# A change to a kernel

A Trainium2 kernel in raw Bass. Each change is traced through the code before it is run; then its result is given, and at the end why.

## The inputs

From the reference program:

~~~python
kernel_name = 'mk_flamingo_gated_d2_seqx_r4_a7a548'
~~~

The reference program's inputs, by name, type and shape:

~~~text
x: float32 [16, 256, 256]
ctx_1024: float32 [16, 256, 256]
g_xattn: float32 [2]
g_ffn: float32 [2]
L0_xattn_igate_w: float32 [8, 768]
L0_xattn_igate_b: float32 [8]
L0_xattn_fgate_w: float32 [8, 768]
L0_xattn_fgate_b: float32 [8]
L0_xattn_ln_scale: float32 [256]
L0_ffn_W_fc: float32 [1024, 256]
L0_ffn_b_fc: float32 [1024]
L0_ffn_A_fc: float32 [16, 256]
L0_ffn_B_fc: float32 [1024, 16]
L0_ffn_W_proj: float32 [256, 1024]
L0_ffn_b_proj: float32 [256]
L0_ffn_A_proj: float32 [16, 1024]
L0_ffn_B_proj: float32 [256, 16]
L1_xattn_Wq: float32 [256, 256]
L1_xattn_Wkv: float32 [256, 512]
L1_xattn_Wc: float32 [256, 256]
L1_ffn_router_w: float32 [256, 8]
L1_ffn_router_b: float32 [8]
L1_ffn_w1: float32 [8, 256, 512]
L1_ffn_b1: float32 [8, 512]
L1_ffn_w2: float32 [8, 512, 256]
L1_ffn_b2: float32 [8, 256]
L1_ffn_sw1: float32 [2, 256, 512]
L1_ffn_sb1: float32 [2, 512]
L1_ffn_sw2: float32 [2, 512, 256]
L1_ffn_sb2: float32 [2, 256]
~~~

## The kernel

This version passes the check below. Parts that the changes do not touch are left out, as marked.

~~~python
from contextlib import ExitStack
import numpy as np
import concourse.bass as bass
from concourse import mybir
from concourse.alu_op_type import AluOpType as ALU
F32 = mybir.dt.float32
F32R = mybir.dt.float32r
BF16 = mybir.dt.bfloat16
ACT = mybir.ActivationFunctionType
AX = mybir.AxisListType
RMAX = bass.bass_isa.ReduceOp.max
P = 128
# ... lines 13 to 21 left out
def after(engine, semaphore, value):
    if not isinstance(value, int) or value > 0:
        engine.wait_ge(semaphore, value)
# ... lines 25 to 28 left out
def cleared_semaphores(nc, ctx, prefix):
# ... lines 30 to 32 left out
    def semaphore(name):
# ... lines 34 to 64 left out
    B, S, D, H = 16, 256, 256, 8
    DH = D // H
    J = S // P
    LO = 32
    HALF = P // 2
class FirstInputs:
    def __init__(self, nc, ctx, sem, ctx_in, ctx_t, ln_scale, ln_s, m_dram):
        S, D, H, J = Mlstm.S, Mlstm.D, Mlstm.H, Mlstm.J
        self.ln_s = ln_s
        self.c_raw = ctx.enter_context(nc.sbuf_tensor("a_c_raw0", [P, J, D], F32))
        self.kt = ctx.enter_context(nc.sbuf_tensor("a_kt0", [P, J, S], F32))
# ... lines 76 to 89 left out
        for some, loaded in self.halves():
# ... lines 91 to 103 left out
        for some, loaded in self.halves():
# ... lines 105 to 109 left out
class LoraWeights:
    LATE = 2
    BANKS = 4
    def __init__(self, nc, ctx, w_fc_t, rank):
        self.ctx = ctx
        def sb(name, shape, dt=F32R):
            return ctx.enter_context(nc.sbuf_tensor("b_" + name, shape, dt))
        self.R, self.D, self.FF = rank, 256, w_fc_t.shape[2]
        self.KD, self.KF = self.D // P, self.FF // P
# ... lines 119 to 141 left out
    def hold_banks(self, nc):
        self.banks = self.ctx.enter_context(nc.psum_tensor("b_banks", [P, self.BANKS, 512], F32))
# ... lines 144 to 178 left out
class GateRows:
    HALVES = 2
    LAST = 2
    def __init__(self, nc, ctx, sem, tok_all, ident, m_dram):
        B, S, H, J = Mlstm.B, Mlstm.S, Mlstm.H, Mlstm.J
        def sb(name, shape):
            return ctx.enter_context(nc.sbuf_tensor("ar_" + name, shape, F32))
# ... lines 186 to 200 left out
    def place(self, queue, n, source, placed):
        H, S, LO = Mlstm.H, Mlstm.S, Mlstm.LO
        for at, dst in ((0, self.f), (LO, self.gate_i)):
            for b in range(2):
                row = H * (2 * n + b)
                at_b = Mlstm.HALF * b + at
                queue.dma_start(dst[row:row + H, :], source[at_b:at_b + H, :]).then_inc(placed, 16)
# ... lines 208 to 242 left out
        rows, done = ((self.a, self.a_done), (self.thr, self.thr_done))[i]
# ... lines 244 to 259 left out
    B, S, H, J = Mlstm.B, Mlstm.S, Mlstm.H, Mlstm.J
# ... lines 261 to 264 left out
        sem = cleared_semaphores(nc, ctx, "a_")
        first = FirstInputs(nc, ctx, sem, ctx_in, ctx_t, ln_scale, lora.ln_s, m_dram)
        rows = GateRows(nc, ctx, sem, tok_all, ident, m_dram)
# ... lines 268 to 271 left out
def mlstm_gates(nc, src, x_all, tanh_g, ident, half_neg, ctx_t, gate_w, gate_b, qt_all, rows, lora, first):
    B, S, D, H, J, LO, HALF = Mlstm.B, Mlstm.S, Mlstm.D, Mlstm.H, Mlstm.J, Mlstm.LO, Mlstm.HALF
    T = 2 * J
    TOK = T * P
    STEPS = B // 2
    R, G = lora.R, lora.G
    with ExitStack() as ctx:
        def sb(name, shape, dt=F32):
            return ctx.enter_context(nc.sbuf_tensor("ag_" + name, shape, dt))
        def bank(name, shape):
            return ctx.enter_context(nc.psum_tensor("ag_" + name, shape, F32))
        sem = cleared_semaphores(nc, ctx, "ag_")
# ... lines 284 to 286 left out
        kt = [sb(f"kt{u}", [P, 2, TOK]) for u in range(STEPS)]
# ... lines 288 to 320 left out
        def _(sync):
# ... lines 322 to 325 left out
            def place(n):
                sync.wait_ge(rows_done, n + 1)
                place_rows(sync, n)
# ... lines 329 to 408 left out
        def _(dve):
# ... lines 410 to 447 left out
            def split_down():
# ... lines 449 to 457 left out
                hi, lo = [lora.w2[:, :, D + R * k:D + R * (k + 1)] for k in range(2)]
# ... lines 459 to 534 left out
def mlstm_heads(nc, sem, x_all, tanh_g, ident, half_neg, ctx_in, ctx_t, qt_all, m_dram, tok_all, rows, lora, first):
    B, S, D, H, DH, J = Mlstm.B, Mlstm.S, Mlstm.D, Mlstm.H, Mlstm.DH, Mlstm.J
    SCALE = float(DH) ** -0.5
    W = S + P
    R = 2
# ... lines 540 to 550 left out
    with ExitStack() as ctx:
        def sb(name, shape, dt=F32):
            return ctx.enter_context(nc.sbuf_tensor("a_" + name, shape, dt))
        ln_s = first.ln_s
        c_raw = [first.c_raw, sb("c_raw1", [P, J, D])]
        kt = [first.kt, sb("kt1", [P, J, S])]
# ... lines 557 to 609 left out
        def _(pool):
# ... lines 611 to 626 left out
            def update_x(n):
# ... lines 628 to 630 left out
                for j in range(J):
                    pool.wait_ge(scaled, J * n + j + 1)
                    xs = x_all[:, J * n + j, :]
# ... lines 634 to 700 left out
        def _(dve):
# ... lines 702 to 704 left out
            def weigh(n, h):
                k = n * H + h
                dve.wait_ge(qk_done, k + PAIR)
                dve.wait_ge(decay_done, 2 * (k + PAIR))
                after(dve, cv_done, k + PAIR - CR)
                at, banks = slice(h, h + PAIR), slice(h % QUAD, h % QUAD + PAIR)
                dve.scalar_tensor_tensor(out=c_mat[:, at, :], in0=qk[:, banks, 0:W], scalar=SCALE, in1=decay[:, at, :],
                                         op0=ALU.mult, op1=ALU.mult).then_inc(c_done, PAIR)
# ... lines 713 to 795 left out
        def _(pe):
            def scores(n, c):
                u = n % R
                cols = slice(n * S, (n + 1) * S)
                for i in range(QUAD):
                    after(pe, c_done, n * H + QUAD * (c - 1) + i + 1)
                    rows = slice(DH * i, DH * (i + 1))
                    pe.matmul(qk[:, i, 0:S], kt[u][rows, c, 0:P], qt_all[rows, c, cols], start=True, stop=True)
                for i in range(QUAD):
                    rows = slice(DH * i, DH * (i + 1))
                    pe.matmul(qk[:, i, S:W], kt[u][rows, c, P:S], qt_all[rows, c, n * S + P:(n + 1) * S],
                              start=True, stop=True).then_inc(qk_done, 1)
# ... lines 808 to 868 left out
class AttnInputs:
    J, S, D, H = 2, 256, 256, 16
# ... lines 871 to 874 left out
    Q_PARTS, K_PARTS = ("hi", "hi", "lo"), ("hi", "lo", "hi")
    def __init__(self, nc, ctx, kept, t):
        def sb(name, shape, dt=F32):
            return ctx.enter_context(nc.sbuf_tensor("c_" + name, shape, dt, side="right"))
        J, S, D = self.J, self.S, self.D
# ... lines 880 to 886 left out
        self.q_split = {part: sb(f"q_{part}", [P, 2, S], F32R) for part in ("hi", "lo")}
        self.k_split = {part: sb(f"k_{part}", [P, 2, S], F32R) for part in ("hi", "lo")}
        self.q_placed, self.k_placed, self.minus_placed = [kept.enter_context(nc.semaphore(f"c_{k}_placed0")) for k in ("q", "k", "minus")]
    def place(self, queue, split, parts, part, dst, placed):
        for r in range(self.PARTS):
            for k in range(2):
                if parts[r] == part:
                    row = self.HALF * k + r
                    queue.dma_start(dst[row:row + self.K3 - r:self.PARTS, :, :].bitcast(F32),
                                    split[part][:, k, :].bitcast(F32)).then_inc(placed, 16)
# ... lines 897 to 900 left out
def phase_lora_ffn(nc, x_all, tanh_g, ident, half_neg, passed, lora, attn):
    D, FF, G, WIDE = lora.D, lora.FF, lora.G, lora.WIDE
    T = 4
    TOK = T * P
    CHUNKS = x_all.shape[1] // T
    KD, KF = D // P, FF // P
    HR = 3
    GR = 2
    EARLY = 5
    LAST = T - 1
    HT = lora.late_hn.shape[1]
    with ExitStack() as ctx:
        def sb(name, shape, dt=F32):
            return ctx.enter_context(nc.sbuf_tensor("b_" + name, shape, dt))
        def bank(name, shape):
            return ctx.enter_context(nc.psum_tensor("b_" + name, shape, F32))
        sem = cleared_semaphores(nc, ctx, "b_")
# ... lines 918 to 929 left out
        hid = [lora.banks[:, i, :] for i in range(HR)]
# ... lines 931 to 939 left out
        gelu_hi = sem("gelu_hi")
        gelu_lo = sem("gelu_lo")
        y_done, x_added, x_biased = sem("y_done"), sem("x_added"), sem("x_biased")
# ... lines 943 to 1028 left out
        def _(pool):
# ... lines 1030 to 1034 left out
            def bias_x(n):
                pool.wait_ge(z_done, n * T + T)
                for t in range(T):
                    xs = x_all[:, n * T + t, :]
# ... lines 1039 to 1044 left out
            def late_update():
# ... lines 1046 to 1049 left out
                for t in range(HT):
                    pool.wait_ge(h_scaled, t + 1)
                    xs = x_all[:, CHUNKS * T - HT + t, :]
# ... lines 1053 to 1072 left out
            pool.tensor_scalar(a_rstd[:], a_mv[:, :, 1], LN_EPS, None, ALU.add).then_inc(a_var_eps, 1)
# ... lines 1074 to 1078 left out
        def _(dve):
# ... lines 1080 to 1105 left out
            def split_gelu(n, m):
                dve.wait_ge(gelu_hi, n * KF + m + 1)
# ... lines 1108 to 1110 left out
            def add_x(n, t):
                dve.wait_ge(y_done, n * T + t + 1)
                dve.wait_ge(x_biased, n * T + T)
                xs = x_all[:, n * T + t, :]
                dve.scalar_tensor_tensor(out=xs, in0=y[t][:, 0:D], scalar=lora.scale[:, 1:2], in1=xs,
                                         op0=ALU.mult, op1=ALU.add).then_inc(x_added, 1)
# ... lines 1117 to 1196 left out
            dve.tensor_tensor(attn.k_split["lo"][:], halves(K_BANK), attn.k_split["hi"][:], ALU.subtract).then_inc(a_k_lo_done, 1)
            first_norm(range(attn.J, AT))
            dve.wait_ge(a_q_hi_done, 1)
            dve.scalar_tensor_tensor(out=attn.q_split["lo"][:], in0=halves(Q_BANK), scalar=attn.SCALE, in1=attn.q_split["hi"][:],
                                     op0=ALU.mult, op1=ALU.subtract).then_inc(a_q_lo_done, 1)
# ... lines 1202 to 1217 left out
        def _(pe):
# ... lines 1219 to 1229 left out
            def base(n, m):
                if m >= HR:
                    pe.wait_ge(gelu_hi, n * KF + m + 1 - HR)
                lora.base(pe, hid[m % HR], m)
            def raised(m):
                lora.raised(pe, hid[m % HR], m).then_inc(hid_done, 1)
            def hidden(n, tail):
                for m in range(KF):
                    base(n, m)
                    if m == 0:
                        pe.wait_ge(low_lo_done, n + 1)
                    raised(m)
                    if tail and m == 1:
                        turn_low2(n - 1)
                    if tail and m == 3:
                        close(n - 1)
# ... lines 1246 to 1254 left out
            def outputs(n):
                transpose_z(n + 1, 0)
                pe.wait_ge(gelu_lo, GR + n * KF + EARLY)
                for t in range(T):
                    pe.wait_ge(x_added, n * T + t + 1)
                    for m in range(EARLY):
                        product(t, m)
                transpose_z(n + 1, 1)
                pe.wait_ge(gelu_lo, GR + n * KF + KF)
                for t in range(T):
                    for m in range(EARLY, KF):
                        mm = product(t, m)
                    mm.then_inc(sums_done, 1)
                    if t == 1:
                        lower(n + 1)
# ... lines 1270 to 1275 left out
            def first_keys():
                pe.wait_ge(gelu_hi, CHUNKS * KF - 2)
# ... lines 1278 to 1285 left out
            def first_queries():
                pe.wait_ge(gelu_hi, CHUNKS * KF - 1)
# ... lines 1288 to 1295 left out
            def outputs_last(n):
                first_rows()
                pe.wait_ge(gelu_lo, GR + n * KF + EARLY)
                for t in range(LAST):
                    pe.wait_ge(x_added, n * T + t + 1)
                    for m in range(EARLY):
                        product(t, m)
                    if t == 0:
                        first_keys()
                first_queries()
                pe.wait_ge(gelu_lo, GR + n * KF + KF)
                for t in range(LAST):
                    for m in range(EARLY, KF):
                        mm = product(t, m)
                    mm.then_inc(sums_done, 1)
                pe.wait_ge(x_added, n * T + T)
                for m in range(KF):
                    mm = product(LAST, m)
                    if m == KF // 2:
                        turn_low2(n, range(LAST))
                mm.then_inc(sums_done, 1)
                close(n, range(LAST))
                turn_low2(n, range(LAST, T))
                close(n + 1, range(LAST, T))
            def turn_low2(n, some=range(T)):
                pe.wait_ge(low2_kept, n * T + some.stop)
# ... lines 1322 to 1324 left out
            def close(n, some=range(T)):
                pe.wait_ge(low2_lo_done, n + 1)
                for t in some:
                    pe.matmul(y[t][:, 0:D], low2[:, t * P:(t + 1) * P], up[:, FF:FF + D], start=False, stop=True,
                              skip_group_check=True).then_inc(y_done, 1)
# ... lines 1330 to 1335 left out
class RoutedRows:
    TILES = 4
    EARLY = 3
    E, KD, FF = 8, 2, 512
    def __init__(self, nc, ctx, router_w, w1_in):
        def sb(name, shape, dt=F32R):
            return ctx.enter_context(nc.sbuf_tensor("d_" + name, shape, dt))
# ... lines 1343 to 1347 left out
        self.banks = [ctx.enter_context(nc.psum_tensor(f"d_bank{i}", [P, 512], F32)) for i in range(self.EARLY)]
# ... lines 1349 to 1351 left out
def phase_attention(nc, x_all, ident, half_neg, attn, routed):
    B, S, D, H = 16, 256, 256, 16
    DH = D // H
    J = S // P
    HALF, PARTS, K3, SCALE = attn.HALF, attn.PARTS, attn.K3, attn.SCALE
    PAIRS = H // 2
# ... lines 1358 to 1361 left out
    R = 3
# ... lines 1363 to 1366 left out
    Q_PARTS, K_PARTS = attn.Q_PARTS, attn.K_PARTS
    PLACED = 16 * 2 * PARTS
    with ExitStack() as ctx:
        def sb(name, shape, dt=F32):
            return ctx.enter_context(nc.sbuf_tensor("c_" + name, shape, dt))
        sem = cleared_semaphores(nc, ctx, "c_")
# ... lines 1373 to 1375 left out
        q_split, k_split = attn.q_split, attn.k_split
        va = [sb(f"va{i}", [P, J, H, OSLOT]) for i in range(R)]
        qt = [attn.qt0] + [sb(f"qt{i}", [P, PAIRS, S], F32R) for i in range(1, R)]
        kt = [attn.kt0] + [sb(f"kt{i}", [P, PAIRS, S], F32R) for i in range(1, R)]
# ... lines 1380 to 1386 left out
        def pb(name, shape):
            return ctx.enter_context(nc.psum_tensor("c_" + name, shape, F32))
# ... lines 1389 to 1410 left out
        k_done, k_hi_done, k_lo_done = sem("k_done"), sem("k_hi_done"), sem("k_lo_done")
        v_done, va_done = sem("v_done"), sem("va_done")
        q_placed = [attn.q_placed] + [sem(f"q_placed{i}") for i in range(1, R)]
        k_placed = [attn.k_placed] + [sem(f"k_placed{i}") for i in range(1, R)]
# ... lines 1415 to 1418 left out
        o_turned, rden_done, y_done, y_turned = sem("o_turned"), sem("rden_done"), sem("y_done"), sem("y_turned")
# ... lines 1420 to 1428 left out
        def _(sync):
# ... lines 1430 to 1432 left out
            def place_k(n):
                after(sync, t_done, H * (n - R + 1))
                sync.wait_ge(k_hi_done, n + 1)
                attn.place(sync, k_split, K_PARTS, "hi", kt[n % R], k_placed[n % R])
                sync.wait_ge(k_lo_done, n + 1)
                attn.place(sync, k_split, K_PARTS, "lo", kt[n % R], k_placed[n % R])
            def place_q(n):
                after(sync, t_done, H * (n - R + 1))
                sync.wait_ge(q_hi_done, n + 1)
                attn.place(sync, q_split, Q_PARTS, "hi", qt[n % R], q_placed[n % R])
                sync.wait_ge(q_lo_done, n + 1)
                attn.place(sync, q_split, Q_PARTS, "lo", qt[n % R], q_placed[n % R])
            def place_maxima(n):
                sync.wait_ge(m_row_done, n + 1)
                for k in range(2):
                    row = HALF * k + K3
                    sync.dma_start(qt[n % R][row:row + 2, :, :].bitcast(F32),
                                   m_row[2 * PAIRS * k:2 * PAIRS * (k + 1), :].bitcast(F32)).then_inc(m_placed[n % R], 16)
            load(2)
# ... lines 1452 to 1458 stand in the diff
            for n in range(B):
                if n + 2 < B:
                    place_q(n + 2)
# ... lines 1462 to 1468 left out
                if n + 3 < B:
                    place_k(n + 3)
        @block.gpsimd
        def _(pool):
            def split_context(n):
                after(pool, c_loaded[n % CR], 16 * (n // CR))
                after(pool, v_done, n)
# ... lines 1476 to 1478 left out
            def rstds(n):
                pool.wait_ge(mv_done, J * n + J)
                after(pool, z_done, J * n)
                pool.tensor_scalar(rstd[:], mean_var[:, :, 1], LN_EPS, None, ALU.add).then_inc(var_eps, 1)
# ... lines 1483 to 1501 left out
            pool.tensor_scalar(d_rstd[:], d_mv[:, :, 1], LN_EPS, None, ALU.add).then_inc(d_var_eps, 1)
# ... lines 1503 to 1505 left out
        def _(act):
# ... lines 1507 to 1509 left out
            def split_k(n):
                act.wait_ge(k_done, n + 1)
                if n >= 1:
                    act.wait_ge(k_placed[(n - 1) % R], PLACED * ((n - 1) // R + 1))
                act.activation(k_split["hi"][:], odd_bank(n)[:], ACT.Copy).then_inc(k_hi_done, 1)
            def split_q(n):
# ... lines 1516 to 1518 left out
                act.activation(q_split["hi"][:], even_bank(n)[:], ACT.Copy, scale=SCALE).then_inc(q_hi_done, 1)
            def keep_values(n):
                act.wait_ge(v_done, n + 1)
# ... lines 1522 to 1545 left out
            for done in (q_hi_done, k_hi_done, zt_hi_done):
                act.sem_inc(done, 1)
            act.activation(primed[:], half_neg[:, 0:1], ACT.Exp).then_inc(primed_done, 1)
            split_zt(1)
            act.wait_ge(built, R)
# ... lines 1551 to 1556 stand in the diff
            split_k(2)
            for n in range(B):
                for s in range(PAIRS):
                    exps(n, s)
# ... lines 1561 to 1581 left out
        def _(dve):
# ... lines 1583 to 1598 left out
            def split_k(n):
                dve.wait_ge(k_hi_done, n + 1)
                dve.tensor_tensor(k_split["lo"][:], odd_bank(n)[:], k_split["hi"][:], ALU.subtract).then_inc(k_lo_done, 1)
            def split_q(n):
                dve.wait_ge(q_hi_done, n + 1)
                dve.scalar_tensor_tensor(out=q_split["lo"][:], in0=even_bank(n)[:], scalar=SCALE, in1=q_split["hi"][:],
                                         op0=ALU.mult, op1=ALU.subtract).then_inc(q_lo_done, 1)
            def maxima(n, p):
                for k in range(2):
                    h = n * H + 2 * p + k
                    dve.wait_ge(s_done, h + 1)
                    dve.tensor_reduce(mx[n % 2][:, :, k, p:p + 1], s_ps[h % SB], AX.X, ALU.max).then_inc(max_done, 1)
# ... lines 1611 to 1616 left out
            def divide(n, half):
# ... lines 1618 to 1623 left out
                dve.tensor_tensor(y[:, :, half * P:(half + 1) * P].rearrange("p j (h d) -> p j h d", d=DH), turned[:, :, :, 0:DH],
                                  rden[:, half].unsqueeze(3).to_broadcast([P, J, H // 2, DH]), ALU.mult).then_inc(y_done, 1)
# ... lines 1626 to 1628 left out
            def add_x(n):
                dve.wait_ge(out_done, n + 1)
                xs = x_all[:, J * n:J * n + J, :]
                dve.tensor_tensor(xs, xs, odd_bank(n)[:], ALU.add).then_inc(x_done, 1)
            def routed_stats(some):
                dve.wait_ge(x_done, 2)
                for t in some:
                    dve.bn_stats(d_stats[:, t, :], x_all[:, t, :]).then_inc(d_stats_done, 1)
                for t in some:
                    dve.wait_ge(d_stats_done, t + 1)
                    dve.bn_aggr(d_mv[:, t, :], d_stats[:, t, :]).then_inc(d_mv_done, 1)
            def routed_norm(some):
                dve.wait_ge(d_rstd_done, 1)
                for t in some:
# ... lines 1643 to 1646 left out
                dve.tensor_tensor(routed.zt_lo[r], d_zt_ps[r], routed.zt_hi[r], ALU.subtract).then_inc(d_zt_lo_done, 1)
            for done in (stats_done, mv_done, z_done):
                dve.sem_inc(done, FIRST * J)
            for done in (q_lo_done, k_lo_done, zt_lo_done):
# ... lines 1651 to 1666 stand in the diff
            split_k(2)
            for n in range(B):
                for s in range(PAIRS):
                    if s == 4 and n >= 1:
# ... lines 1671 to 1673 left out
                    n_max, p_max = divmod(n * PAIRS + s + LEAD, PAIRS)
                    if n_max < B:
                        maxima(n_max, p_max)
                        if p_max == PAIRS - 1:
# ... lines 1678 to 1703 left out
        def _(pe):
            def transpose_z(n):
                pe.wait_ge(z_done, J * n + J)
                after(pe, k_lo_done, min(n, 2))
# ... lines 1708 to 1712 left out
            def project_k(n):
                pe.wait_ge(ct_lo_done, n + 1)
                after(pe, va_done, min(n, 2))
                after(pe, y_done, 2 * (n - 3) + 1)
# ... lines 1717 to 1722 left out
            def project_q(n):
                pe.wait_ge(zt_lo_done, n + 1)
                for k in range(2):
                    cols = slice(k * P, (k + 1) * P)
                    for c in range(2):
# ... lines 1728 to 1741 stand in the diff
                    pe.wait_ge(q_placed[u], PLACED * (n // R + 1))
                    pe.wait_ge(k_placed[u], PLACED * (n // R + 1))
                first = n * H + 2 * p
                after(pe, max_done, first + 2 - SB)
                for j in range(J):
                    for k in range(2):
                        rows = slice(HALF * k, HALF * k + K3)
                        mm = pe.matmul(s_ps[(first + k) % SB][:, j, :], qt[u][rows, p, j * P:(j + 1) * P], kt[u][rows, p, :],
                                       start=True, stop=True)
                        if j == J - 1:
                            mm.then_inc(s_done, 1)
            def turn_max(n):
                pe.wait_ge(m_tok_done, n + 1)
                pe.wait_ge(zt_lo_done, min(n + 3, FIRST))
                pe.wait_ge(k_lo_done, min(n + 2, 3))
# ... lines 1757 to 1761 left out
            def shifted_scores(n, p):
# ... lines 1763 to 1769 left out
                for i in range(J):
                    for k in range(2):
                        rows = slice(HALF * k, HALF * k + K_MAX)
                        mm = pe.matmul(t_bank(n, p, k)[:, i, :], kt[u][rows, p, i * P:(i + 1) * P], qt[u][rows, p, :], start=True, stop=True)
# ... lines 1774 to 1787 left out
            def turn_outputs(n, half):
# ... lines 1789 to 1792 left out
                else:
                    pe.wait_ge(y_done, 2 * n + 1)
                    pe.wait_ge(k_lo_done, min(n + 4, B))
# ... lines 1796 to 1799 left out
            def turn_y(n):
                pe.wait_ge(y_done, 2 * n + 2)
# ... lines 1802 to 1832 left out
                    three_passes(pe, routed.banks[m][:, 0:S], (routed.w1_hi[:, c, cols], routed.w1_lo[:, c, cols]),
                                 (routed.zt_hi[0][:, c, :], routed.zt_lo[0][:, c, :]), c == 0, c == routed.KD - 1)
            for done in (q_done, k_done, zt_done):
                pe.sem_inc(done, 1)
# ... lines 1837 to 1852 stand in the diff
            for p in range(LEAD - PAIRS):
                scores(1, p)
            pe.wait_ge(attn.minus_placed, 32)
            pe.wait_ge(minus_placed, 32 * (R - 1))
            for n in range(B):
                for s in range(PAIRS):
                    if n < B - 1 or s == 0:
                        shifted_scores(n, s)
                    if n == B - 1 and s + 1 < PAIRS:
                        shifted_scores(n, s + 1)
                    n_max, p_max = divmod(n * PAIRS + s + LEAD, PAIRS)
                    if n_max < B:
                        scores(n_max, p_max)
# ... lines 1866 to 1869 left out
                    if s == 3 and n + 2 < B:
                        project_v(n + 2)
# ... lines 1872 to 1895 left out
def moe_sizes(x_all, router_w, w2_in):
    class S:
        D, E, NE, FF = 256, router_w.shape[2], w2_in.shape[0], w2_in.shape[2] * P
        TILES = x_all.shape[1]
        T = 2
        TOK = T * P
        CHUNKS = TILES // T
        KD, KF = D // P, FF // P
        TOP = 2
# ... lines 1905 to 1909 left out
def phase_moe(nc, x_all, tanh_g, ident, half_neg, passed, routed, router_w, router_b, w1_in, b1_in, w2_in, b2_in, out):
# ... lines 1911 to 1914 left out
    with ExitStack() as ctx:
        def sb(name, shape, dt=F32):
            return ctx.enter_context(nc.sbuf_tensor("d_" + name, shape, dt))
        sem = cleared_semaphores(nc, ctx, "d_")
        class M:
            prob = sb("prob", [P, S.TILES, S.TOP])
# ... lines 1921 to 1923 left out
            half_tanh = sb("half_tanh", [P, 1])
# ... lines 1925 to 1934 left out
            banks = routed.banks + [ctx.enter_context(nc.psum_tensor(f"d_bank{i}", [P, 512], F32)) for i in range(routed.EARLY, 8)]
# ... lines 1936 to 1966 left out
def moe_route(nc, S, M, ctx, sem_of, x_all, tanh_g, ident, half_neg, routed, w1_in, router_b, b1_in, w2_in, z_rows, zt_kept):
    E, NE, KD, KF, FF, D, T, TOK, TOP = S.E, S.NE, S.KD, S.KF, S.FF, S.D, S.T, S.TOK, S.TOP
    TILES, CHUNKS = S.TILES, S.CHUNKS
    HR, GR = 3, 4
# ... lines 1971 to 1975 left out
    GT = 4 * T
# ... lines 1977 to 1981 left out
    def sb(name, shape, dt=F32):
        return ctx.enter_context(nc.sbuf_tensor("dr_" + name, shape, dt))
    def sem(name):
        return sem_of("r_" + name)
# ... lines 1986 to 2024 left out
    with nc.sbuf_tensor("dr_z", [P, TILES - routed.TILES, D], F32) as z:
# ... lines 2026 to 2039 left out
    hid_done, gelu_hi, gelu_full, gelu_lo = sem("hid_done"), sem("gelu_hi"), sem("gelu_full"), sem("gelu_lo")
    y_done, x_added = sem("y_done"), sem("x_added")
# ... lines 2042 to 2050 left out
    def on_sync(sync):
# ... lines 2052 to 2094 left out
        for half in range(2):
            sync.wait_ge(scattered[half], 16 * TILES * TOP // 2)
# ... lines 2097 to 2100 left out
    def on_gpsimd(pool):
        def rstds(q):
            pool.wait_ge(mv_done, PT * (q + 1))
            pool.tensor_scalar(rstd[q % NR][:], mean_var[q % NR][:, :, 1], LN_EPS, None, ALU.add).then_inc(var_eps, 1)
            pool.wait_ge(var_eps, q + 1)
            pool.tensor_tensor(rstd[q % NR][:], rstd[q % NR][:], half_neg[:, 0:PT], ALU.pow).then_inc(rstd_done, 1)
        def scatter(i):
            group, place = i // GT, i % GT
# ... lines 2109 to 2111 left out
            pool.wait_ge(gelu_hi, KF * (2 * group + 3) + apart)
# ... lines 2113 to 2137 left out
    def on_scalar(act, turn_experts):
# ... lines 2139 to 2145 left out
        def hidden(n, m):
            act.wait_ge(hid_done, n * KF + m + 1)
            after(act, gelu_lo, n * KF + m + 1 - GR)
            if m == 0:
                after(act, y_done, n - 1)
            act.activation(g_full[:, m % GR, :], hid_bank(n, m)[:, 0:TOK], ACT.Gelu, bias=b1[:, E, m:m + 1]).then_inc(gelu_full, 1)
            act.activation(g_hi[n % 2][:, m, :], hid_bank(n, m)[:, 0:TOK], ACT.Gelu, bias=b1[:, E, m:m + 1]).then_inc(gelu_hi, 1)
# ... lines 2153 to 2188 left out
    def on_vector(dve, turn_experts):
# ... lines 2190 to 2207 left out
        def hidden(n, m):
            dve.wait_ge(gelu_hi, n * KF + m + 1)
            dve.wait_ge(gelu_full, n * KF + m + 1)
            dve.tensor_tensor(g_lo[n % 2][:, m, :], g_full[:, m % GR, :], g_hi[n % 2][:, m, :], ALU.subtract).then_inc(gelu_lo, 1)
        def output(n):
            dve.wait_ge(y_done, n + 1)
            xs = x_all[:, T * n:T * (n + 1), :]
            dve.scalar_tensor_tensor(out=xs, in0=y_bank(n, n % 2), scalar=M.half_tanh[:, 0:1], in1=xs, op0=ALU.mult, op1=ALU.add).then_inc(x_added, 1)
# ... lines 2216 to 2228 left out
        def mark(g):
# ... lines 2230 to 2235 left out
            dve.tensor_tensor(both[g % 2][:, 0:GT, :], pick[:, :, 0, :], pick[:, :, 1, :], ALU.add).then_inc(both_done, 1)
# ... lines 2237 to 2287 left out
        def prepare_biases():
            dve.tensor_scalar(M.half_tanh[:], tanh_g[:, 3:4], 1.0 / (NE - E), None, ALU.mult).then_inc(ready, 1)
# ... lines 2290 to 2345 left out
    def on_tensor(pe, turn_experts):
# ... lines 2347 to 2374 left out
        def hidden(n, m):
            if m == 0:
                if n < DIRECT:
                    pe.wait_ge(zt_lo_done, n + 1)
                else:
                    pe.wait_ge(zt_loaded[n % 2], 16 * ((n - DIRECT) // 2 + 1))
            after(pe, gelu_hi, n * KF + m + 1 - HR)
            tokens = (zt_hi[n], zt_lo[n]) if n < DIRECT else (zt_in[n % 2][:, 0], zt_in[n % 2][:, 1])
            multiply(hid_bank(n, m), m, tokens)
# ... lines 2384 to 2389 left out
        def hidden_late(n, u):
            pe.wait_ge(zt_loaded[u], 8 * (n - u) + (16 - 16 * ((DIRECT + 1 - u) // 2)))
            for m in range(KF):
                if isinstance(n, int) and n == MID:
                    if m < HR:
                        pe.wait_ge(gelu_hi, MID * KF - (MID * KF - 1 - m) % HR)
                    else:
                        pe.wait_ge(pos_done, GROUPS - 1)
                else:
                    pe.wait_ge(gelu_hi, KF * n + (m + 1 - KF))
                multiply(M.banks[m], m, (zt_in[u][:, 0], zt_in[u][:, 1]))
        def output(n, u):
# ... lines 2402 to 2417 left out
            mm.then_inc(y_done, 1)
# ... lines 2419 to 2456 left out
    stage.gelu_lo, stage.y_done, stage.x_added, stage.exp_done, stage.den, stage.diff = gelu_lo, y_done, x_added, exp_done, den, diff
    return stage
def moe_experts(nc, S, M, ctx, sem_of, route, ident, passed, w1_in, w2_in, b2_in, z_rows, y_rows, zt_kept):
    E, KD, KF, FF, D, T, TOK = S.E, S.KD, S.KF, S.FF, S.D, S.T, S.TOK
    HR, AHEAD = 4, 2
    ORDER = (("load_w", 3), ("begin", 1), ("split_w", 2), ("load", 4), ("turn_in", 2), ("first", 1), ("second", 0))
    def sem(name):
        return sem_of("e_" + name)
    def one(name, shape, dt=F32):
        return ctx.enter_context(nc.sbuf_tensor(f"de_{name}", shape, dt))
# ... lines 2467 to 2476 left out
    hid = M.banks[0:HR]
# ... lines 2478 to 2486 left out
    hid_done, gelu_full, gelu_hi, gelu_lo = sem("hid_done"), sem("gelu_full"), sem("gelu_hi"), sem("gelu_lo")
    y_done, y_copied = sem("y_done"), sem("y_copied")
# ... lines 2489 to 2513 left out
    def on_sync(sync):
# ... lines 2515 to 2525 left out
        def store(i, u):
            if isinstance(i, int) and i == LAST_TILE - 1:
                sync.wait_ge(hid_done, KF * LAST_TILE)
                for n in (1, 2):
                    load_kept(n)
            if isinstance(i, int) and i == AHEAD:
                sync.dma_start(s1_raw, w1_in[S.NE - 1, :, 0:KD * FF].rearrange("p (c f) -> p c f", c=KD)).then_inc(last_loaded, 16)
                load_kept(0)
            if isinstance(i, int) and i == LAST_TILE - 2:
                sync.wait_ge(last_lo, 1)
                sync.dma_start(s2_raw, w2_in[S.NE - 1]).then_inc(last_loaded, 16)
            sync.wait_ge(y_copied, i + 1)
            sync.dma_start(y_rows[bass.ds(i * TOK, TOK), :].rearrange("(t p) d -> p t d", p=P), ys[u][:]).then_inc(stored[u], 16)
# ... lines 2539 to 2542 left out
    def on_gpsimd(pool):
# ... lines 2544 to 2558 left out
        def share_bias():
            shared = out_bias[:, E, :]
            pool.wait_ge(bias_loaded, 16)
            for e in range(E + 1, S.NE):
                pool.tensor_tensor(shared, shared, out_bias[:, e, :], ALU.add).then_inc(bias_shared, 1)
# ... lines 2564 to 2566 left out
            for e in range(E):
                pool.tensor_tensor(out_bias[:, e, :], out_bias[:, e, :], shared, ALU.add).then_inc(bias_shared, 1)
        pipeline(pool, S.PAIR_TILES, ORDER, {"split_w": split_w, "load": load})
    def on_scalar(act):
# ... lines 2571 to 2573 left out
        def gelu(i, u, m):
            act.wait_ge(hid_done, KF * i + m + 1)
            after(act, gelu_lo, KF * (i - 1) + m + 1)
            if m == 0:
                if prepared(i):
                    act.wait_ge(route.gelu_lo, KF * S.CHUNKS)
                    act.wait_ge(route.y_done, S.CHUNKS - 1 + i)
                after(act, y_done, i - 1)
            act.activation(g_full[:, m, :], hid[m][:, 0:TOK], ACT.Gelu, bias=bias[u][:, m:m + 1]).then_inc(gelu_full, 1)
            act.activation(g_hi[u][:, m, :], hid[m][:, 0:TOK], ACT.Gelu, bias=bias[u][:, m:m + 1]).then_inc(gelu_hi, 1)
# ... lines 2584 to 2594 left out
    def on_vector(dve):
# ... lines 2596 to 2603 left out
        def low_part(i, u, m):
            dve.wait_ge(gelu_hi, KF * i + m + 1)
# ... lines 2606 to 2615 left out
        def second(i, u):
            if isinstance(i, int) and i == LAST_TILE - 2:
                split_last(0, M.s1_lo, s1_raw, M.s1_hi)
            dve.wait_ge(y_done, i + 1)
# ... lines 2620 to 2623 left out
            dve.tensor_tensor(ys[u][:], y_ps[u], out_bias[:, bass.ds(e, 1), :].broadcast_to([P, T, D]), ALU.add).then_inc(y_copied, 1)
# ... lines 2625 to 2627 left out
    def on_tensor(pe):
# ... lines 2629 to 2631 left out
        def hidden(i, u, m):
            after(pe, gelu_hi, KF * (i - 1) + m + 1)
            for c in range(KD):
                cols = slice(FF * c + P * m, FF * c + P * (m + 1))
                mm = three_passes(pe, hid[m][:, 0:TOK], (w_hi[u][:, cols], w_lo[u][:, cols]),
                                  (zt_hi[u][:, c, :], zt_lo[u][:, c, :]), c == 0, c == KD - 1)
            mm.then_inc(hid_done, 1)
        def begin(i, u):
# ... lines 2640 to 2644 left out
            hidden(i, u, 0)
        def first(i, u):
            for m in range(1, KF):
                hidden(i, u, m)
        def second(i, u):
# ... lines 2650 to 2655 left out
            for t in range(T):
                cols = slice(t * P, (t + 1) * P)
                for m in range(KF):
                    hi, lo = [w[:, bass.ds(e, 1), m, :].rearrange("p e f -> p (e f)") for w in (M.w2_hi, M.w2_lo)]
                    mm = three_passes(pe, y_ps[u][:, t, :], (g_hi[u][:, m, cols], g_lo[u][:, m, cols]), (hi, lo), m == 0, m == KF - 1)
            mm.then_inc(y_done, 1)
# ... lines 2662 to 2666 left out
    stage.gelu_lo, stage.y_done, stage.y_copied = gelu_lo, y_done, y_copied
    return stage
def moe_combine(nc, S, M, sem_of, route, experts, x_all, tanh_g, zt_kept, y_rows, out):
    E, NE, KD, KF, FF, D, T, TOK, TOP = S.E, S.NE, S.KD, S.KF, S.FF, S.D, S.T, S.TOK, S.TOP
    CHUNKS = S.CHUNKS
# ... lines 2672 to 2677 stand in the diff
    b1, w1_hi, w1_lo, w2_hi, w2_lo = M.b1, M.s1_hi, M.s1_lo, M.s2_hi, M.s2_lo
    g_full, g_hi, g_lo = M.g_full, M.g_hi, M.g_lo
    rows = [M.w2_lo[:, u].bitcast(F32) for u in range(RR)]
    hid = M.banks[0:HR]
    y = [M.banks[6 + u][:].rearrange("p (t d) -> p t d", t=T) for u in range(2)]
    gathered = [sem(f"gathered{u}") for u in range(RR)]
# ... lines 2684 to 2689 stand in the diff
            sync.wait_ge(kept_loaded[n % 2], 16 * (n // 2))
            if n >= HEAD + 2:
                sync.wait_ge(hid_done, KF * (n - 1))
            sync.dma_start(kept[n].bitcast(F32), zt_kept[n].rearrange("p k t -> p (k t)")).then_inc(kept_loaded[n % 2], 16)
# ... lines 2694 to 2699 stand in the diff
        for n in range(CHUNKS):
            if n + 2 >= HEAD + 2 and n + 2 < CHUNKS:
# ... lines 2702 to 2716 stand in the diff
    def on_scalar(act):
        act.wait_ge(experts.gelu_lo, KF * S.PAIR_TILES)
        act.wait_ge(experts.y_done, S.PAIR_TILES)
        for n in range(CHUNKS):
            for m in range(KF):
                act.wait_ge(hid_done, n * KF + m + 1)
                after(act, gelu_lo, n * KF + m + 1 - GR)
                if m == 0:
                    after(act, y_done, n - 1)
                act.activation(g_full[:, m % GR, :], hid[m % HR][:, 0:TOK], ACT.Gelu, bias=b1[:, NE - 1, m:m + 1]).then_inc(gelu_full, 1)
                act.activation(g_hi[n % 2][:, m, :], hid[m % HR][:, 0:TOK], ACT.Gelu, bias=b1[:, NE - 1, m:m + 1]).then_inc(gelu_hi, 1)
    def on_vector(dve):
        chain = Chain(dve, prob_done, 4)
        chain.begin(0)
        def probabilities():
            second = M.prob[:, :, 1:2].rearrange("p t a -> p (t a)")
            first = M.prob[:, :, 0:1].rearrange("p t a -> p (t a)")
            dve.wait_ge(route.exp_done, 1)
            chain(dve.tensor_scalar(route.diff[:], route.den[:], 1.0, None, ALU.add))
            chain(dve.reciprocal(route.diff[:], route.diff[:]))
            chain(dve.tensor_scalar(first, route.diff[:], tanh_g[:, 3:4], None, ALU.mult))
# ... lines 2738 to 2769 stand in the diff
            for m in range(KF):
                after(pe, gelu_hi, n * KF + m + 1 - HR)
                cols = slice(m * P, (m + 1) * P)
                for c in range(KD):
                    mm = three_passes(pe, hid[m % HR][:, 0:TOK], (w1_hi[:, c, cols], w1_lo[:, c, cols]),
                                      (tokens[:, TOK * c:TOK * (c + 1)], tokens[:, TOK * (KD + c):TOK * (KD + c + 1)]), c == 0, c == KD - 1)
                mm.then_inc(hid_done, 1)
        def outputs(n, u):
            pe.wait_ge(gelu_lo, n * KF + KF)
# ... lines 2779 to 2789 stand in the diff
            hidden(n, n % 2, kept[n])
            if n == 1:
                pe.wait_ge(experts.last_lo, 2)
                pe.wait_ge(experts.y_copied, S.PAIR_TILES)
            outputs(n - 1, (n - 1) % 2)
        loops = (CHUNKS - HEAD) // 2
        for i in range(loops):
            for k in range(2):
                n = 2 * i + (HEAD + k)
                hidden(n, (HEAD + k) % 2, kept[HEAD + k])
                outputs(n - 1, (HEAD + k - 1) % 2)
        for n in range(HEAD + 2 * loops, CHUNKS + 1):
            if n < CHUNKS:
                hidden(n, n % 2, kept[n])
            outputs(n - 1, (n - 1) % 2)
# ... lines 2805 to 2817 left out
def flamingo_kernel(nc, t, out, phases="ABCD"):
    with ExitStack() as ctx:
        x_all = ctx.enter_context(nc.sbuf_tensor("x_all", [P, 32, 256], F32))
# ... lines 2821 to 2883 left out
~~~

## The check

Each version is built for the chip and then run in the instruction-level simulator with its race detector on. The run must end, and the outputs must be finite and agree with the reference within bounds. A version can fail by a data race, a semaphore race, a deadlock, NaN or inf, wrong values, a read of memory that it has not written, or a refusal by the build. The simulator fills memory that was never written with NaN and refuses most reads of bytes that still belong to an earlier tile. The race detector takes semaphore waits and drains, with what follows from them, as order. Queue order serves between TensorE's matmuls and transposes, except in the row-tile case below; on another engine it does not order a compute instruction's write after an earlier compute instruction's read, whatever the distance. It also counts as data races, when nothing orders them, two engines on one PSUM bank and 32-partition quadrant, reads included; two matmuls from different row tiles of one tiling mode into one bank and quadrant; and two Pool instructions in which different Q7 cores both read or both write the same 16 partitions, the cores being counted from each operand's start partition. A wait on an engine's compute instruction covers its earlier compute instructions. Most reads of SBUF or PSUM bytes last written under another tensor's name are refused, padding included.

## Change 1, to the kernel above

~~~diff
--- before.py
+++ after.py
@@ -1452,7 +1452,8 @@
             for i in range(1, R):
                 attn.place_minus(sync, kt[i], minus_placed)
             place_q(1)
-            place_k(1)
+            sync.wait_ge(k_lo_done, 2)
+            attn.place(sync, k_split, K_PARTS, "lo", kt[1], k_placed[1])
             load(3)
             place_maxima(0)
             place_k(2)
@@ -1551,6 +1552,8 @@
             keep_values(0)
             split_q(1)
             split_k(1)
+            act.wait_ge(k_hi_done, 2)
+            attn.place(act, k_split, K_PARTS, "hi", kt[1], k_placed[1])
             keep_values(1)
             split_zt(2)
             max_rows(0)
@@ -1651,16 +1654,15 @@
                 dve.sem_inc(done, 1)
             maxima(0, 0)
             split_zt(1)
-            maxima(0, 1)
-            maxima(0, 2)
+            for p in range(1, 4):
+                maxima(0, p)
             split_q(1)
-            maxima(0, 3)
+            maxima(0, 4)
             split_k(1)
-            maxima(0, 4)
-            maxima(0, 5)
+            for p in range(5, 7):
+                maxima(0, p)
             split_zt(2)
-            for p in range(6, PAIRS):
-                maxima(0, p)
+            maxima(0, 7)
             split_max(0)
             for p in range(LEAD - PAIRS):
                 maxima(1, p)
@@ -1728,14 +1730,15 @@
                         mm = three_passes(pe, even_bank(n)[:, k, :], (w_hi[:, c, cols], w_lo[:, c, cols]),
                                           (zt_hi[:, c, :], zt_lo[:, c, :]), c == 0, c == 1)
                 mm.then_inc(q_done, 1)
-            def project_v(n):
+            def project_v(n, some=range(J)):
                 pe.wait_ge(q_lo_done, n + 1)
-                for j in range(J):
+                for j in some:
                     cols = slice(j * P, (j + 1) * P)
                     for c in range(2):
                         mm = three_passes(pe, even_bank(n)[:, j, :], (ct_hi[:, c, cols], ct_lo[:, c, cols]),
                                           (w_hi[:, c, 2 * D:3 * D], w_lo[:, c, 2 * D:3 * D]), c == 0, c == 1)
-                mm.then_inc(v_done, 1)
+                if some.stop == J:
+                    mm.then_inc(v_done, 1)
             def scores(n, p):
                 u = n % R
                 if p == 0:
@@ -1837,16 +1840,17 @@
             scores(0, 0)
             transpose_z(1)
             scores(0, 1)
-            project_v(0)
+            project_v(0, range(1))
             scores(0, 2)
+            project_v(0, range(1, J))
+            scores(0, 3)
             project_q(1)
-            scores(0, 3)
+            scores(0, 4)
             project_k(1)
-            scores(0, 4)
+            scores(0, 5)
             project_v(1)
-            scores(0, 5)
+            scores(0, 6)
             transpose_z(2)
-            scores(0, 6)
             scores(0, 7)
             project_k(2)
             turn_max(0)
@@ -2672,6 +2676,7 @@
     HR, GR = 4, 4
     RR = 4
     HEAD = 3
+    LAST = CHUNKS - 1
     def sem(name):
         return sem_of("c_" + name)
     kept, kept_loaded = experts.kept_at, experts.kept_loaded
@@ -2684,6 +2689,8 @@
     x_stored, prob_done = sem("x_stored"), sem("prob_done")
     hid_done, gelu_hi, gelu_full, gelu_lo = sem("hid_done"), sem("gelu_hi"), sem("gelu_full"), sem("gelu_lo")
     y_done, weighed, x_added = sem("y_done"), sem("weighed"), sem("x_added")
+    last_done, last_added = sem("last_done"), sem("last_added")
+    y_last = [y[LAST % 2][:, 0, :]] + [hid[t][:, 0:D] for t in range(1, T)]
     out_tiles = out.rearrange("b (j p) d -> p (b j) d", p=P)
     def on_sync(sync):
         def load(n):
@@ -2694,6 +2701,9 @@
         def store(n):
             sync.wait_ge(x_added, n + 1)
             sync.dma_start(out_tiles[:, T * n:T * (n + 1), :], x_all[:, T * n:T * (n + 1), :]).then_inc(x_stored, 16)
+        def store_last(t):
+            sync.wait_ge(last_added, t + 1)
+            sync.dma_start(out_tiles[:, T * LAST + t, :], x_all[:, T * LAST + t, :]).then_inc(x_stored, 16)
         sync.wait_ge(experts.y_done, S.PAIR_TILES)
         for n in range(HEAD, HEAD + 2):
             load(n)
@@ -2702,15 +2712,16 @@
                 load(n + 2)
             if n >= 1:
                 store(n - 1)
-        store(CHUNKS - 1)
-        sync.wait_ge(x_stored, 16 * CHUNKS)
+        for t in range(T):
+            store_last(t)
+        sync.wait_ge(x_stored, 16 * (CHUNKS - 1 + T))
     def on_gpsimd(pool):
         for u in range(2):
             pool.wait_ge(experts.stored[u], 16 * ((S.PAIR_TILES + 1 - u) // 2))
         for n in range(CHUNKS):
             after(pool, weighed, T * TOP * (n - RR + 1))
             for t in range(T):
-                after(pool, gelu_hi, KF * n + (KF // T) * t - 1)
+                after(pool, gelu_hi, KF * n + (KF // T) * (t if n < LAST else 0) - 1)
                 for k in range(TOP):
                     pool.indirect_dma_start(rows[n % RR][:, t * TOP + k, :], None, y_rows,
                                             bass.IndirectOffsetOnAxis(ap=M.pos[:, T * n + t, k:k + 1], axis=0)).then_inc(gathered[n % RR], 16)
@@ -2738,32 +2749,45 @@
             chain(dve.tensor_tensor(second, first, route.den[:], ALU.mult))
         def hidden(n):
             for m in range(KF):
+                if n == LAST and m % 2 == 1:
+                    weigh_one(n - 1, m // 2 // T, m // 2 % T)
                 dve.wait_ge(gelu_hi, n * KF + m + 1)
                 dve.wait_ge(gelu_full, n * KF + m + 1)
                 dve.tensor_tensor(g_lo[n % 2][:, m, :], g_full[:, m % GR, :], g_hi[n % 2][:, m, :], ALU.subtract).then_inc(gelu_lo, 1)
+        def weigh_one(n, k, t):
+            dve.wait_ge(gathered[n % RR], 16 * T * TOP * (n // RR + 1))
+            if k > 0:
+                dve.wait_ge(weighed, T * (TOP * n + k))
+            xs = x_all[:, T * n + t, :]
+            dve.scalar_tensor_tensor(out=xs, in0=rows[n % RR][:, t * TOP + k, :], scalar=M.prob[:, T * n + t, k:k + 1], in1=xs,
+                                     op0=ALU.mult, op1=ALU.add).then_inc(weighed, 1)
         def weigh(n):
-            dve.wait_ge(gathered[n % RR], 16 * T * TOP * (n // RR + 1))
             for k in range(TOP):
-                if k > 0:
-                    dve.wait_ge(weighed, T * (TOP * n + k))
                 for t in range(T):
-                    xs = x_all[:, T * n + t, :]
-                    dve.scalar_tensor_tensor(out=xs, in0=rows[n % RR][:, t * TOP + k, :], scalar=M.prob[:, T * n + t, k:k + 1], in1=xs,
-                                             op0=ALU.mult, op1=ALU.add).then_inc(weighed, 1)
+                    weigh_one(n, k, t)
+        def outputs_last(t):
+            dve.wait_ge(weighed, T * TOP * CHUNKS)
+            dve.wait_ge(last_done, t + 1)
+            xs = x_all[:, T * LAST + t, :]
+            dve.scalar_tensor_tensor(out=xs, in0=y_last[t], scalar=M.half_tanh[:, 0:1], in1=xs, op0=ALU.mult,
+                                     op1=ALU.add).then_inc(last_added, 1)
         def outputs(n):
             dve.wait_ge(weighed, T * TOP * (n + 1))
             dve.wait_ge(y_done, n + 1)
             xs = x_all[:, T * n:T * (n + 1), :]
             dve.scalar_tensor_tensor(out=xs, in0=y[n % 2], scalar=M.half_tanh[:, 0:1], in1=xs, op0=ALU.mult,
                                      op1=ALU.add).then_inc(x_added, 1)
-        for n in range(CHUNKS + 1):
-            if n < CHUNKS:
-                hidden(n)
+        for n in range(CHUNKS):
+            hidden(n)
             if n == 0:
                 probabilities()
-            if n >= 1:
+            if 1 <= n < LAST:
                 weigh(n - 1)
                 outputs(n - 1)
+        weigh(LAST)
+        outputs(LAST - 1)
+        for t in range(T):
+            outputs_last(t)
     def on_tensor(pe):
         def hidden(n, u, tokens):
             pe.wait_ge(kept_loaded[u], 16 + 8 * (n - u))
@@ -2779,11 +2803,14 @@
             after(pe, x_added, n - 1)
             for t in range(T):
                 cols = slice(t * P, (t + 1) * P)
-                out_y = y[u][:, t, :]
+                out_y = y_last[t] if n == LAST else y[u][:, t, :]
                 for m in range(KF):
                     mm = three_passes(pe, out_y, (g_hi[u][:, m, cols], g_lo[u][:, m, cols]),
                                       (w2_hi[:, m, :], w2_lo[:, m, :]), m == 0, m == KF - 1)
-            mm.then_inc(y_done, 1)
+                if n == LAST:
+                    mm.then_inc(last_done, 1)
+            if n < LAST:
+                mm.then_inc(y_done, 1)
         pe.wait_ge(experts.last_lo, 1)
         hidden(0, 0, kept[0])
         for n in range(1, HEAD):
~~~

### Trace

1. The diff, hunk by hunk.
 - Sync, attention: `place_k(1)` becomes a wait on `k_lo_done` 2 plus the "lo" placements into `kt[1]`, counted on `k_placed[1]`.
 - Act, attention: after `split_k(1)`, a wait on `k_hi_done` 2 and the "hi" placements into `kt[1]`, same semaphore.
 - DVE prologue: `maxima(0, p)` is regrouped around `split_q(1)`, `split_k(1)` and `split_zt(2)`.
 - PE: `project_v` takes `some`. The prologue splits `project_v(0)` in two and shifts `scores(0, p)` and `transpose_z(2)`.
 - Combine, names: `LAST`, `last_done`, `last_added`, and `y_last` over bank 7 and bank 1.
 - Combine, sync: the last store is split by tile, with the final count `16 * (CHUNKS - 1 + T)`.
 - Combine, pool: the `gelu_hi` threshold is relaxed for n = LAST.
 - Combine, DVE: `weigh_one`, interleaving inside `hidden(LAST)`, `outputs_last`, and a new loop tail.
 - Combine, PE: the last chunk writes `y_last[t]` and counts on `last_done`.

2. Does `k_placed[1]` still reach its count, and is the source kept? `K_PARTS` is ("hi", "lo", "hi") and PARTS is 3. The hi part gives 2 × 2 DMAs and lo gives 1 × 2, so 6 × 16 = 96 = `PLACED`. The waits (`scores(1, 0)`, and act's `split_k(2)` on `k_placed[1]`) want the full 96, so the two queues cannot meet it with a subset. The next increments come from `place_k(4)`, behind `t_done` 32 and `k_hi_done` 5, and act reaches the latter only after its own 96 wait. The Trainium skill's DMA page says a full count is what marks landed data, and that is what is waited for. The hi source is complete before issue by `act.wait_ge(k_hi_done, 2)`, with the preset 1 plus one increment. The DVE's lo overwrite in `split_k(2)` waits `k_hi_done` 3, which follows act's wait. This closes. The rows of `place_minus` are not printed; the hi parts write the same rows as before, likely apart from them.

3. Can the attention prologue lock? The PE order is now scores 0, transpose_z(1), scores 1, v(0) first half, scores 2, v(0) second half, scores 3, q(1), scores 4, k(1), scores 5, v(1), scores 6, transpose_z(2), scores 7, k(2). The DVE order is maxima 0, split_zt(1), maxima 1 to 3, split_q(1), maxima 4, split_k(1), maxima 5 and 6, split_zt(2), maxima 7. Each split follows only maxima whose scores precede its producer: split_q(1) needs scores 3 before q(1), split_k(1) needs scores 4 before k(1), and split_zt(2) needs scores 6 before transpose_z(2). `scores(0, p)` waits `max_done` 2p + 2 - SB. With SB at least 2, the tightest case for p = 7 is 14, reached by maxima 6, which stands before split_zt(2). For p = 4 it is 8, maxima 3, before split_q(1). For p = 5 it is 10, maxima 4, before split_k(1). No cycle appears.

4. Does splitting `project_v(0)` let a reader in early? `v_done` is incremented only when `some.stop == J`, so `range(1)` (stop 1) gives none and `range(1, 2)` gives one. The reader `keep_values(0)` waits on `v_done`, and so does `split_context`, which overwrites `ct_hi` and `ct_lo`. The two j groups are whole before the next starts, so a cleared written-bit costs nothing. `project_k(1)` still waits `va_done` 1, and `transpose_z(2)` still waits `k_lo_done` 2. This closes.

5. Combine sizes. `x_all` has 32 tiles, T = 2, so CHUNKS = 16 and LAST = 15. TOP = 2. What is KF? `RoutedRows.FF` is 512, which gives KF = 4. Independently, the expert stage has `HR, AHEAD = 4, 2`, `hid = M.banks[0:HR]` and `hidden(i, u, m)` for every m below KF indexing `hid[m]`; KF above 4 would index past the list. In `hidden_late`, `M.banks[m]` for all m below KF out of 8 banks would leave none for y at KF = 8. So KF is 4.

6. PSUM for the last chunk. `y_last[0]` is `y[1][:, 0, :]` in bank 7, last read by DVE `outputs(13)`; `after(pe, x_added, 14)` covers that. `y_last[1]` is `hid[1][:, 0:256]` in bank 1, last read by both gelus of chunk 15, m = 1. `pe.wait_ge(gelu_lo, 64)` covers them, because DVE waits on both `gelu_hi` and `gelu_full` before each `gelu_lo`. While DVE reads bank 7, PE writes bank 1, so there is no shared bank. Each output is 256 fp32 columns, within a bank. This closes.

7. Counts on other engines. `y_done` now ends at 15; act wants at most 14. `x_stored` gets 15 + 2 increments of 16, matching 16 × 17. Pool at n = 15 waits `weighed` 4 × 12 = 48 and `gelu_hi` 59, both reached during chunk 15 or before. The relaxed threshold only affects timing, since the slot is guarded by `weighed`.

8. Does the DVE weigh every row once? For n = 1 to 14 the loop calls `weigh(n - 1)`, so chunks 0 to 13 are weighed: 14 × 4 = 56 on `weighed`. At n = 15, `if 1 <= n < LAST` is false, so chunk 14 depends on `hidden(15)`. There, m runs 0 to 3:
 - m = 1: `weigh_one(14, 1 // 2 // 2, 1 // 2 % 2)` = (14, k 0, t 0), `weighed` 57.
 - m = 3: `weigh_one(14, 3 // 2 // 2, 3 // 2 % 2)` = (14, k 0, t 1), `weighed` 58.
 The pairs (k 1, t 0) and (k 1, t 1) would need m = 5 and m = 7, which do not exist.

9. What follows? `weigh(LAST)` starts. k = 0 waits only on `gathered[3]` ≥ 16 × 4 × 4 = 256, from chunks 3, 7, 11 and 15, all issued. Two increments bring `weighed` to 60. Then k = 1 executes `dve.wait_ge(weighed, T * (TOP * n + k))` = 2 × 31 = 62. Only DVE `weigh_one` increments `weighed`, and the DVE is the one waiting at 60. Nothing can raise it.

10. The stall spreads: `outputs(14)` is never reached, `x_added` stays at 14, and sync sits in `store(14)` waiting for 15. PE, act and pool finish their work, since none needs more than `x_added` 14 or `weighed` 48. The kernel does not end.

11. Weighing. Steps 2 to 7 turn up no race and no illegal operand. The missing two `weigh_one` calls are certain on every schedule and block the DVE before any wrong row is stored. A wrong value in chunk 14 would need the kernel to get past that wait, which it cannot. The forecast is a hang at `weighed` 60 against 62.

Verdict before the run: it deadlocks (chance of passing: 3 in 100).

### Result

The version deadlocked.

~~~text
DeadlockException: Deadlock detected!
simulate(): machine quiescent with 6 timeline(s) still parked — deadlock:
  Core 0: DVE waits for an instruction of its own.
  The program has branches, so an instruction said to be still to come may never run.
  Core 0: DVE is stuck at I-14352 (TensorScalarPtr, kernel.py:2762): d_c_weighed (Sem193) is 60 and must be >= 62. DVE I-14352 (TensorScalarPtr, kernel.py:2762) would add 1, but DVE is stuck at it; 1 more instruction would add to it.
  Core 0: SP is stuck at I-11389 (DMACopy, kernel.py:2703): d_c_x_added (Sem194) is 14 and must be >= 15. DVE I-14358 (TensorScalarPtr, kernel.py:2778) would add 1, but comes 4 instructions after I-14352, where DVE is stuck.
  Core 0: PL is stuck at I-17360 (EventSemaphore, just before kernel.py:1919): barrier_Pool_Activation_PE_DVE_SP_gather (Sem96) is 2 and must be >= 4. PE I-17366 (Drain) would add 1, but comes 1 instruction after I-17354, where PE is stuck; 5 more instructions would add to it.
  Core 0: PE is stuck at I-17354 (EventSemaphore, just after kernel.py:21): barrier_Pool_Activation_PE_DVE_SP_release (Sem97) is 0 and must be >= 1. PL I-17361 (EventSemaphore, just before kernel.py:1919) would add 4, but comes 1 instruction after I-17360, where PL is stuck; 1 more instruction would add to it.
  ... the rest is left out
~~~

## Trying a fix

Steps 8 and 9 found this fault: DVE at line 2762 holds `d_c_weighed` 60 against 62, while SP at line 2703 has `d_c_x_added` 14 against 15. A repair can issue all four chunk 14 weighings before `weigh(LAST)`, still interleaved through `hidden(LAST)`.

~~~diff
--- before.py
+++ after.py
@@ -2750,6 +2750,6 @@
         def hidden(n):
             for m in range(KF):
-                if n == LAST and m % 2 == 1:
-                    weigh_one(n - 1, m // 2 // T, m // 2 % T)
+                if n == LAST:
+                    weigh_one(n - 1, m // T, m % T)
                 dve.wait_ge(gelu_hi, n * KF + m + 1)
                 dve.wait_ge(gelu_full, n * KF + m + 1)
~~~

With KF 4, m from 0 to 3 yields (0, 0), (0, 1), (1, 0), (1, 1). `weighed` is 58 before k becomes 1, then 60, and `weigh(LAST)` takes it to 62 and 64. The earlier wait at m = 0 needs chunk 14's gathers, which need only `weighed` 44 and `gelu_hi` 57, both past by then. The remaining risk is a race or wrong value that the deadlock hid in the last stores or the attention prologue. Chance of passing: 90 in 100.

The patched version passed the check.

The run confirms that all four chunk 14 weighings now precede `weigh(LAST)` and that the check finds no second fault; the patched version was not run on a chip. The patch cures the fault and keeps every hunk. It gives up the spacing of one weighing per two trips: each trip of `hidden(LAST)` now starts with one, the first before any low part of chunk 15. The printed code shows no other place to mend.

## Why change 1 failed

With KF 4, `hidden(LAST)` makes only two of chunk 14's four `weigh_one` calls, the pairs with k 0, so `weighed` is 60 when `weigh(LAST)` waits for 62. Only the waiting instruction and later ones of the same engine would add to it, and an in-order engine cannot pass such a wait; this follows from the code and the message. Before the change, `if n >= 1` ran `weigh(n - 1)` for every chunk, all four calls together and in order, so each absolute count on `weighed` was met by calls already made. A chip would hang too (not run): the Trainium skill's page on debugging hangs names unsatisfiable semaphore waits as a cause.

The trace in hindsight. Step 8 decided it, by enumerating m from 0 to 3; steps 9 and 10 carried the counts to what the message prints. Step 5 had to infer KF = 4, and the message and the passing run agree with it. Step 3 assumed SB of at least 2, and step 2 guessed at the rows of `place_minus`; both rest on left-out lines. The patched version keeps the attention hunks, the `y_last` banks and the store counts of steps 2 to 4, 6 and 7, so its pass settles those doubts for the check, not for the chip.

To carry over. When a nested loop's calls are spread over another loop's trips, list every (k, t) pair that the index arithmetic yields at the real trip count, and compare the increments made with the next absolute wait on that semaphore.
